# A change to a kernel

A Trainium2 kernel in raw Bass. Each change is traced through the code before it is run; then its result is given, and at the end why.

## The inputs

From the reference program:

~~~python
kernel_name = 'mk_conv_preact_d2_conv_nchw64_r2_66e8d2'
~~~

The reference program's inputs, by name, type and shape:

~~~text
x: float32 [16, 32, 64, 64]
L0_conv_w: float32 [32, 32, 3, 3]
L0_conv_b: float32 [32]
L0_conv_w_child: float32 [32, 32, 3, 3]
L0_conv_b_child: float32 [32]
L0_conv_gate: float32 [1]
L1_conv_dictionary: float32 [512, 256]
~~~

## The kernel

This version passes the check below. Parts that the changes do not touch are left out, as marked.

~~~python
import numpy as np
import concourse.bass as bass
import concourse.mybir as mybir
from contextlib import ExitStack
F32 = mybir.dt.float32
BF16 = mybir.dt.bfloat16
U32 = mybir.dt.uint32
ALU = mybir.AluOpType
ACT = mybir.ActivationFunctionType
AX = mybir.AxisListType
def build_program(nc, x_in, w_in, b_in, wc_in, bc_in, gate_in, dict_in, out):
    IMAGES, C, H, W = x_in.shape
    P = 128
    ATOM_DIM, ATOMS = dict_in.shape
    PATCH = 4
    GR = H // PATCH
    PIX = GR * W
    PAD_W = W + 2
    STEPS = 5
    IMG_R = 4
    ROUNDS = IMAGES // IMG_R
    TILES = 4
    CHUNKS = ATOMS // P
    TAPS = 9
    HALF = PIX // 2
    GN_EPS = 1e-5
    DIAG_EPS = 1e-5
    SCALE_EPS = 1e-5
    NORM_EPS = 1e-10
    JUNK = 6
    ctx = ExitStack()
    with ctx:
        def sb(name, shape, dt=F32):
            return ctx.enter_context(nc.sbuf_tensor(name, shape, dt))
        def sem(name):
            return ctx.enter_context(nc.semaphore(name))
        gram_dram = nc.dram_tensor("gram", [ATOMS, ATOMS], F32, kind="Internal").ap()
        ident = sb("ident", [P, P])
        ones = sb("ones", [P, P])
        same_channel = sb("same_channel", [P, P])
        center = sb("center", [P, P])
        iota = sb("iota", [P, ATOMS])
        rank = sb("rank", [P, 8])
        w_taps = sb("w_taps", [P, 3, P])
        w_mid = sb("w_mid", [P, IMG_R, P])
# ... lines 46 to 52 left out
        xa = sb("xa", [P, IMG_R, GR + 1, PAD_W])
        bn_x = sb("bn_x", [P, IMG_R, 3, 6])
        bn_1 = sb("bn_1", [P, IMG_R, 2, 6])
# ... lines 56 to 61 stand in the diff
        rows = [sb(f"rows{s}", [P, STEPS - 1, TILES, ATOMS]) for s in range(2)]
        diag = [sb(f"diag{s}", [P, TILES, STEPS - 1, P]) for s in range(2)]
        junk = sb("junk", [P, JUNK, ATOMS], BF16)
        top = [sb(f"top{s}", [P, TILES, 8]) for s in range(2)]
        top_i = [sb(f"top_i{s}", [P, TILES, 8], U32) for s in range(2)]
        enc = [sb(f"enc{s}", [P, TILES, 8]) for s in range(2)]
        free = [sb(f"free{s}", [P, TILES, 8, STEPS - 1]) for s in range(2)]
        keep = [sb(f"keep{s}", [P, TILES, 8]) for s in range(2)]
        best = [sb(f"best{s}", [P, TILES], U32) for s in range(2)]
        idx_u = [sb(f"idx_u{s}", [P, STEPS, TILES], U32) for s in range(2)]
        idx = [sb(f"idx{s}", [P, TILES, STEPS]) for s in range(2)]
        h_at = [sb(f"h_at{s}", [P, TILES]) for s in range(2)]
        g_at = [sb(f"g_at{s}", [P, TILES, STEPS - 1]) for s in range(2)]
        n_inv = [sb(f"n_inv{s}", [P, TILES, STEPS, STEPS]) for s in range(2)]
        prod = [sb(f"prod{s}", [P, TILES, STEPS - 1, STEPS - 1]) for s in range(2)]
        w_vec = [sb(f"w_vec{s}", [P, TILES, STEPS - 1]) for s in range(2)]
        a_vec = [sb(f"a_vec{s}", [P, TILES, STEPS - 1]) for s in range(2)]
        aw = [sb(f"aw{s}", [P, TILES, STEPS - 1]) for s in range(2)]
        d_neg = [sb(f"d_neg{s}", [P, TILES]) for s in range(2)]
        d_k = [sb(f"d_k{s}", [P, TILES]) for s in range(2)]
        rd = [sb(f"rd{s}", [P, TILES, STEPS]) for s in range(2)]
        c_neg = [sb(f"c_neg{s}", [P, TILES]) for s in range(2)]
        dx = [sb(f"dx{s}", [P, TILES, STEPS]) for s in range(2)]
# ... lines 85 to 95 stand in the diff
        h = [ctx.enter_context(nc.psum_tensor(f"h{s}", [P, TILES, ATOMS], F32)) for s in range(2)]
        conv_ps = ctx.enter_context(nc.psum_tensor("conv_ps", [P, 2, HALF], F32))
        back_ps = [ctx.enter_context(nc.psum_tensor(f"back_ps{b}", [P, 2, 2 * P], F32)) for b in range(2)]
# ... lines 99 to 111 left out
        d_t_ps = sem("d_t_ps")
        d_t_done = sem("d_t_done")
# ... lines 114 to 128 stand in the diff
        y_stats_ps = sem("y_stats_ps")
        y_var = sem("y_var")
        y_root = sem("y_root")
        y_params = sem("y_params")
# ... lines 133 to 136 left out
        rows_in = [[sem(f"rows_in{s}_{j}") for j in range(STEPS - 1)] for s in range(2)]
        dx_ready = [sem(f"dx_ready{s}") for s in range(2)]
# ... lines 139 to 150 stand in the diff
        block = ctx.enter_context(nc.Block())
        held = {eng: sem(f"held_{name}") for name, eng in (('pool', nc.gpsimd), ('pe', nc.tensor), ('act', nc.scalar), ('dve', nc.vector))}
        def hold(eng, signal, value):
            eng.wait_ge(signal, value)
            eng.sem_inc(held[eng], 1)
        @block.sync
        def _(sp):
            for i, (w_d, b_d) in enumerate([(w_in, b_in), (wc_in, bc_in)]):
                for q in range(PATCH):
                    part = slice(q * C, (q + 1) * C)
# ... lines 161 to 209 stand in the diff
            def step(ins):
                nonlocal n
                n += 1
                ins.then_inc(pool_step, 1)
                pool.wait_ge(pool_step, n)
            step(nc.gpsimd.memset(ident[:, :], 0.0))
            step(nc.gpsimd.memset(same_channel[:, :], 0.0))
            step(nc.gpsimd.memset(center[:, :], 0.0))
# ... lines 218 to 230 stand in the diff
                for t in range(TILES):
# ... lines 232 to 258 stand in the diff
        def _(pe):
            def mm(dst, lhs, rhs, start, stop, skip=False):
                return nc.tensor.matmul(dst, lhs, rhs, start=start, stop=stop, skip_group_check=skip)
            pe.sem_inc(coef_t_ps, 1)
            pe.wait_ge(const_done, 1)
            pe.wait_ge(w_sum_ready, 1)
            mm(conv_ps[:, 0, 0:2], ones[:, :], w_sum[:, :], True, True).then_inc(w_sum_ps, 1)
# ... lines 266 to 268 left out
            last.then_inc(d_sq_ps, 1)
            def x_sums(f):
                pe.wait_ge(x_stats, f + 1)
                mm(conv_ps[:, 0, 0:2 * IMG_R], same_channel[:, :], st_x[:, :, :].rearrange("p m a -> p (m a)"),
                   True, True).then_inc(x_stats_ps, 1)
# ... lines 274 to 280 left out
            last.then_inc(d_t_ps, 1)
            for k in range(CHUNKS):
                for c in range(PATCH):
                    last = mm(h[0][:, 2 * k, :], d_sb[:, c, k * P:(k + 1) * P], d_sb[:, c, :], c == 0, c == PATCH - 1)
            last.then_inc(gram_ps, 1)
            def y_sums(f):
                pe.wait_ge(y_stats, f + 1)
# ... lines 288 to 310 stand in the diff
                    pe.wait_ge(h_read[s], STEPS * f)
                for t in range(TILES):
                    zt = z[:, 2 * s + t // 2, t % 2 * HALF:(t % 2 + 1) * HALF].rearrange("p (n c) -> p c n", c=PATCH)
                    for c in range(PATCH):
                        last = mm(h[s][:, t, :], zt[:, c, :], d_sb[:, c, :], t % 2 == 0 and c == 0, c == PATCH - 1, True)
                    if t % 2:
                        last.then_inc(h_ready[s], 1)
            def update(r, s, k):
                pe.wait_ge(rows_in[s][k], 16 * TILES * (r + 1))
                for t in range(TILES):
                    pe.wait_ge(diag_ready[s], TILES * (r * (STEPS - 1) + k) + t + 1)
                    for j in range(k + 1):
                        last = mm(h[s][:, t, :], diag[s][:, t, j, :], rows[s][:, j, t, :], False, j == k, True)
                    if t % 2:
                        last.then_inc(h_ready[s], 1)
            def back(r, s):
# ... lines 327 to 338 stand in the diff
                        for c2 in range(2):
                            c = 2 * half + c2
                            if isinstance(n, int):
# ... lines 342 to 348 left out
                        last.then_inc(recon_ps, 1)
# ... lines 350 to 353 left out
            pe.wait_ge(d_t_done, 1)
            for s in range(2):
# ... lines 356 to 365 stand in the diff
                        update(r, s, k)
                        if front:
# ... lines 368 to 382 left out
        def _(act):
            act.wait_ge(w_loaded, 16 * (4 * PATCH + 1))
            nc.scalar.activation(gate[:, 1:2], gate[:, 0:1], ACT.Sigmoid).then_inc(gate_done, 1)
            act.wait_ge(d_loaded, 16 * PATCH)
            nc.scalar.activation(d_tmp[:, :, :], d_sb[:, :, :], ACT.Square).then_inc(d_sq, 1)
            act.wait_ge(d_nrm, 1)
            nc.scalar.activation(d_norm[:, 1, :], d_norm[:, 0, :], ACT.Sqrt).then_inc(d_root, 1)
            def root(ready, done, which, f):
                act.wait_ge(ready, f + 1)
                nc.scalar.activation(gn[:, which, 5, :], gn[:, which, 4, :], ACT.Sqrt).then_inc(done, 1)
# ... lines 393 to 400 stand in the diff
                n = IMG_R * f + m
                hold(act, conv_done, 2 * n + 2)
                for b in range(2):
                    nc.scalar.activation(image_of(x1, n)[:, b * HALF:(b + 1) * HALF], conv_ps[:, b, :], ACT.Identity,
                                         bias=gn[:, 0, 10, m:m + 1]).then_inc(x1_done, 1)
            def norm_y(f, m):
                n = IMG_R * f + m
                if m == 0:
                    act.wait_ge(y_params, f + 1)
                    act.wait_ge(x1_done, 2 * IMG_R * (f + 1))
# ... lines 411 to 414 left out
            def scores(r, s, k):
                for b in range(2):
                    act.wait_ge(h_ready[s], 2 * (STEPS * r + k) + b + 1)
                    if b == 0 and not (isinstance(r, int) and r == 0 and k == 0):
                        act.wait_ge(h_read[s], STEPS * r + k)
                    nc.scalar.activation(score[s][:, 2 * b:2 * b + 2, :], h[s][:, 2 * b:2 * b + 2, :], ACT.Abs
                                         ).then_inc(score_ready[s], 1)
            def diags(r, s, k):
                act.wait_ge(dx_ready[s], (STEPS - 1) * r + k + 1)
                if not (isinstance(r, int) and r == 0 and k == 0):
                    act.wait_ge(h_ready[s], 2 * (STEPS * r + k) + 2)
                for t in range(TILES):
                    for j in range(k + 1):
                        last = nc.scalar.activation(diag[s][:, t, j, :], ident[:, :], ACT.Copy, scale=dx[s][:, t, j:j + 1])
                    last.then_inc(diag_ready[s], 1)
            def out_back(r, s):
                for i in range(2):
# ... lines 432 to 442 stand in the diff
            for k in range(CHUNKS):
# ... lines 444 to 453 stand in the diff
            for s in range(2):
                scores(0, s, 0)
# ... lines 456 to 493 stand in the diff
                        norm_y(f, m)
                    scores(f, 0, 0)
                    scores(f, 1, 0)
                out_back(r, 0)
# ... lines 498 to 502 left out
        def _(dve):
            v = nc.vector
            n = 0
# ... lines 506 to 521 stand in the diff
                step(v.memset(rank[:, c:c + 1], 1024.0 * (8 - c)))
            for s in range(2):
                step(v.memset(n_inv[s][:, :, :, :], 0.0))
                step(v.memset(rd[s][:, :, :], 1.0))
            sync()
            for s in range(2):
                for k in range(STEPS):
# ... lines 529 to 535 stand in the diff
                    g += rows_
                sync()
                step(v.bn_aggr(out=st_x[:, m, :], in_=bn_x[:, m, :, :]))
            def to_moments(st, done, which):
                sync()
                step(v.tensor_tensor(gn[:, which, 0, :], st[:, :, 0], st[:, :, 0], ALU.mult))
                sync()
                n_before = n
                step(v.tensor_tensor(st[:, :, 1], st[:, :, 1], gn[:, which, 0, :], ALU.add))
                sync()
                dve.sem_inc(done, 1)
# ... lines 547 to 557 left out
            def norm_params(f, which, root_done, done):
                g = gn[:, which]
                dve.wait_ge(root_done, f + 1)
                step(v.reciprocal(g[:, 6, :], g[:, 5, :]))
                sync()
                step(v.tensor_tensor(g[:, 6, :], g[:, 6, :], g[:, 4, :], ALU.mult))
                sync()
                step(v.tensor_tensor(g[:, 7, :], g[:, 5, :], g[:, 6, :], ALU.add))
                sync()
                step(v.tensor_scalar(g[:, 7, :], g[:, 7, :], 0.5, None, ALU.mult))
                sync()
                step(v.reciprocal(g[:, 8, :], g[:, 7, :]))
                step(v.tensor_scalar(g[:, 10, :], g[:, 1, :], b_eff[:, 0:1], None, ALU.add))
# ... lines 571 to 586 stand in the diff
                src = x1[:, n_img, :] if isinstance(n_img, int) else x1[:, bass.ds(n_img, 1), :].rearrange("p a n -> p (a n)")
                for b in range(2):
# ... lines 589 to 693 stand in the diff
            dve.sem_inc(w_sum_ready, 1)
# ... lines 695 to 713 left out
            step(v.scalar_tensor_tensor(out=b_eff[:, :], in0=b_raw[:, 1:2], scalar=gate[:, 1:2], in1=b_raw[:, 0:1],
                                        op0=ALU.mult, op1=ALU.add))
            sync()
# ... lines 717 to 726 stand in the diff
            dve.sem_inc(w_ready, 1)
# ... lines 728 to 732 left out
            dve.sem_inc(d_nrm, 1)
# ... lines 734 to 745 left out
            for c in range(PATCH):
# ... lines 747 to 754 stand in the diff
            sync()
# ... lines 756 to 759 left out
            dve.sem_inc(gram_sb_done, 1)
# ... lines 761 to 764 left out
            norm_params(0, 1, y_root, y_params)
            def body(r, front):
# ... lines 767 to 820 stand in the diff
_INS = ['x', 'L0_conv_w', 'L0_conv_b', 'L0_conv_w_child', 'L0_conv_b_child', 'L0_conv_gate', 'L1_conv_dictionary']
def kernel(**inputs):
# ... lines 823 to 828 left out
    for name in _INS:
        a = _np.ascontiguousarray(inputs[name])
        arrays[f"in_{name}"] = a
        args.append(nc.dram_tensor(f"in_{name}", a.shape, _mybir.dt.from_np(a.dtype), kind="ExternalInput").ap())
# ... lines 833 to 836 left out
~~~

## The check

Each version is built for the chip and then run in the instruction-level simulator with its race detector on. The run must end, and the outputs must be finite and agree with the reference within bounds. A version can fail by a data race, a semaphore race, a deadlock, NaN or inf, wrong values, a read of memory that it has not written, or a refusal by the build. The simulator fills memory that was never written with NaN and refuses most reads of bytes that still belong to an earlier tile.

## Change 1, to the kernel above

~~~diff
--- before.py
+++ after.py
@@ -56,6 +56,7 @@
         st_x = sb("st_x", [P, IMG_R, 2])
         st_1 = sb("st_1", [P, IMG_R, 2])
         gn = sb("gn", [P, 2, 12, IMG_R])
+        xb = sb("xb", [P, 2, GR, PAD_W])
         x1 = sb("x1", [P, IMAGES, PIX])
         z = sb("z", [P, IMG_R, PIX])
         score = [sb(f"score{s}", [P, TILES, ATOMS]) for s in range(2)]
@@ -85,11 +86,10 @@
         x_neg = [sb(f"x_neg{s}", [P, TILES, STEPS]) for s in range(2)]
         picked = sb("picked", [P, TILES, STEPS, ATOMS])
         coef_t = sb("coef_t", [P, CHUNKS, 2 * P])
-        y = sb("y", [P, 2, PIX])
         w_raw = z[:, 0, 0:2 * C * TAPS].rearrange("p (i n) -> p i n", i=2)
         w_tmp = z[:, 1, 0:3 * C * TAPS].rearrange("p (i n) -> p i n", i=3)
-        d_tmp = y[:, 0, :].rearrange("p (c a) -> p c a", a=ATOMS)
-        d_norm = y[:, 1, :].rearrange("p (c a) -> p c a", a=ATOMS)
+        d_tmp = x1[:, IMAGES - 1, :].rearrange("p (c a) -> p c a", a=ATOMS)
+        d_norm = x1[:, IMAGES - 2, :].rearrange("p (c a) -> p c a", a=ATOMS)
         w_t = z[:, 2, 0:TAPS * C].rearrange("p (t c) -> p t c", c=C)
         gram = coef_t[:, :, :]
         iota_i = junk[:, 0:2, :].rearrange("p a n -> p (a n)").bitcast(U32)
@@ -114,15 +114,15 @@
         gram_ps = sem("gram_ps")
         gram_sb_done = sem("gram_sb_done")
         gram_stored = sem("gram_stored")
-        x_loaded = [sem(f"x_loaded{m}") for m in range(IMG_R)]
+        xa_loaded = [sem(f"xa_loaded{m}") for m in range(IMG_R)]
+        xb_loaded = [sem(f"xb_loaded{m}") for m in range(2)]
         x_stats = sem("x_stats")
         x_stats_ps = sem("x_stats_ps")
         x_var = sem("x_var")
         x_root = sem("x_root")
         x_params = sem("x_params")
         x_normed = sem("x_normed")
-        conv_in = sem("conv_in")
-        conv_turn = sem("conv_turn")
+        w_mid_ready = sem("w_mid_ready")
         conv_done = sem("conv_done")
         x1_done = sem("x1_done")
         y_stats = sem("y_stats")
@@ -139,12 +139,11 @@
         diag_ready = [sem(f"diag_ready{s}") for s in range(2)]
         h_read = [sem(f"h_read{s}") for s in range(2)]
         picked_ready = sem("picked_ready")
-        coef_ready = sem("coef_ready")
         coef_t_ps = sem("coef_t_ps")
         coef_t_done = sem("coef_t_done")
         recon_ps = sem("recon_ps")
         y_done = sem("y_done")
-        y_stored = [sem(f"y_stored{m}") for m in range(IMG_R)]
+        y_stored = sem("y_stored")
         dve_step = sem("dve_step")
         pool_step = sem("pool_step")
         act_step = sem("act_step")
@@ -161,49 +160,55 @@
                     sp.dma_start(w_raw[part, i, :], w_d.rearrange("o i a b -> o (i a b)")).then_inc(w_loaded, 16)
                     sp.dma_start(b_raw[part, i:i + 1], b_d.rearrange("(o i) -> o i", i=1)).then_inc(w_loaded, 16)
             sp.dma_start(gate[:, 0:1], gate_in.rearrange("(a b) -> a b", a=1).to_broadcast([P, 1])).then_inc(w_loaded, 16)
-            def load(f, m):
-                if isinstance(f, int):
-                    src = x_in[IMG_R * f + m]
-                else:
-                    src = x_in[bass.ds(IMG_R * f + m, 1)].rearrange("a c r w -> (a c) r w")
-                sp.dma_start(xa[0:C, m, 1:GR + 1, 1:W + 1], src[:, PATCH - 1:H:PATCH, :]).then_inc(x_loaded[m], 16)
-                for q in range(1, PATCH):
-                    sp.dma_start(xa[q * C:(q + 1) * C, m, 0:GR, 1:W + 1],
-                                 src[:, q - 1:H:PATCH, :]).then_inc(x_loaded[m], 16)
-            for m in range(IMG_R):
-                sp.sem_inc(y_stored[m], 16 * PATCH)
+            def source(n):
+                return x_in[n] if isinstance(n, int) else x_in[bass.ds(n, 1)].rearrange("a c r w -> (a c) r w")
+            def load_a(n, m):
+                src = source(n)
+                for q in range(PATCH - 1):
+                    sp.dma_start(xa[q * C:(q + 1) * C, m, 0:GR, 1:W + 1], src[:, q:H:PATCH, :]).then_inc(xa_loaded[m], 16)
+                sp.dma_start(xa[3 * C:4 * C, m, 1:GR + 1, 1:W + 1], src[:, PATCH - 1:H:PATCH, :]).then_inc(xa_loaded[m], 16)
+            def load_b(n, m):
+                src = source(n)
+                for q in range(PATCH - 1):
+                    sp.dma_start(xb[q * C:(q + 1) * C, m % 2, 0:GR, 1:W + 1], src[:, q + 1:H:PATCH, :]).then_inc(xb_loaded[m % 2], 16)
+                sp.dma_start(xb[3 * C:4 * C, m % 2, 0:GR - 1, 1:W + 1], src[:, PATCH:H:PATCH, :]).then_inc(xb_loaded[m % 2], 16)
             sp.wait_ge(pads_zero, 1)
-            load(0, 0)
-            load(0, 1)
+            load_a(0, 0)
+            load_a(1, 1)
             d_view = dict_in.rearrange("(c r x) a -> r c (x a)", r=PATCH, x=PATCH)
             for q in range(PATCH):
                 sp.dma_start(d_sb[q * C:(q + 1) * C, :, :].rearrange("p x a -> p (x a)"), d_view[q]).then_inc(d_loaded, 16)
-            load(0, 2)
-            load(0, 3)
+            load_a(2, 2)
+            load_a(3, 3)
+            load_b(0, 0)
+            load_b(1, 1)
             sp.wait_ge(gram_sb_done, 1)
             sp.dma_start(gram_dram.rearrange("(k p) a -> p k a", p=P), gram[:, :, :]).then_inc(gram_stored, 16)
-            def loads_ahead(f):
+            def loads_ahead(f, more=True):
                 for m in range(IMG_R):
-                    sp.wait_ge(conv_done, 2 * (IMG_R * (f - 1) + m) + 2)
-                    load(f, m)
+                    n = IMG_R * f + m
+                    if more or m + 2 < IMG_R:
+                        sp.wait_ge(conv_done, 2 * n + 2)
+                        load_b(n + 2, m)
+                    if more:
+                        load_a(n + IMG_R, m)
             def stores(r):
                 for m in range(IMG_R):
-                    sp.wait_ge(y_done, 2 * (IMG_R * r + m) + 4)
-                    if isinstance(r, int):
-                        dst = out[IMG_R * r + m]
-                    else:
-                        dst = out[bass.ds(IMG_R * r + m, 1)].rearrange("a c r w -> (a c) r w")
+                    n = IMG_R * r + m
+                    sp.wait_ge(y_done, 2 * n + 4)
+                    dst = out[n] if isinstance(n, int) else out[bass.ds(n, 1)].rearrange("a c r w -> (a c) r w")
                     for q in range(PATCH):
-                        sp.dma_start(dst[:, q:H:PATCH, :],
-                                     y[q * C:(q + 1) * C, m % 2, :].rearrange("p (g w) -> p g w", w=W)).then_inc(y_stored[m], 16)
-            loads_ahead(1)
+                        part = slice(q * C, (q + 1) * C)
+                        src = x1[part, n, :] if isinstance(n, int) else x1[part, bass.ds(n, 1), :].rearrange("p a n -> p (a n)")
+                        sp.dma_start(dst[:, q:H:PATCH, :], src.rearrange("p (g w) -> p g w", w=W)).then_inc(y_stored, 16)
+            loads_ahead(0)
             with sp.Fori(0, ROUNDS - 2) as r:
-                loads_ahead(r + 2)
+                loads_ahead(r + 1)
                 stores(r)
+            loads_ahead(ROUNDS - 1, False)
             stores(ROUNDS - 2)
             stores(ROUNDS - 1)
-            for m in range(IMG_R):
-                sp.wait_ge(y_stored[m], 16 * PATCH * (ROUNDS + 1))
+            sp.wait_ge(y_stored, 16 * PATCH * IMAGES)
         @block.gpsimd
         def _(pool):
             n = 0
@@ -218,13 +223,13 @@
             step(nc.gpsimd.memset(ones[:, :], 1.0))
             step(nc.gpsimd.iota(iota_i[:, :], pattern=[[1, ATOMS]], base=0, channel_multiplier=0))
             def put_ones(t, offset):
-                step(nc.gpsimd.affine_select(out=t[:, :], in_=t[:, :], compare_op=ALU.not_equal, fill=1.0,
-                                             base=-offset, pattern=[[1, P]], channel_multiplier=-1))
-            put_ones(ident, 0)
+                step(nc.gpsimd.affine_select(out=t, in_=t, compare_op=ALU.not_equal, fill=1.0,
+                                             base=-offset, pattern=[[1, t.shape[1]]], channel_multiplier=-1))
+            put_ones(ident[:, :], 0)
             for q in range(1 - PATCH, PATCH):
-                put_ones(same_channel, q * C)
-            put_ones(center, -C)
-            put_ones(center, P - C)
+                put_ones(same_channel[:, :], q * C)
+            put_ones(center[:, 0:P // 2], 0)
+            put_ones(center[:, P // 2:P], -C)
             nc.gpsimd.tensor_copy(iota[:, :], iota_i[:, :]).then_inc(const_done, 1)
             def gather(r, s, k):
                 hold(pool, idx_ready[s], (STEPS - 1) * r + k + 1)
@@ -232,27 +237,11 @@
                     pool.indirect_dma_start(out=rows[s][:, k, t, :], out_offset=None, in_=gram_dram[:, :],
                                             in_offset=bass.IndirectOffsetOnAxis(ap=idx_u[s][:, k, t:t + 1], axis=0)
                                             ).then_inc(rows_in[s][k], 16)
-            pool_base = n
-            def sum_picked(r, s):
-                for t in range(TILES):
-                    i = 4 * (TILES * s + t)
-                    pool.wait_ge(picked_ready, TILES * (2 * r + s) + t + 1)
-                    base = pool_base + 8 * 4 * r + i
-                    nc.gpsimd.tensor_tensor(picked[:, t, 0, :], picked[:, t, 0, :], picked[:, t, 1, :], ALU.add).then_inc(pool_step, 1)
-                    nc.gpsimd.tensor_tensor(picked[:, t, 2, :], picked[:, t, 2, :], picked[:, t, 3, :], ALU.add).then_inc(pool_step, 1)
-                    pool.wait_ge(pool_step, base + 2)
-                    nc.gpsimd.tensor_tensor(picked[:, t, 0, :], picked[:, t, 0, :], picked[:, t, 2, :], ALU.add).then_inc(pool_step, 1)
-                    pool.wait_ge(pool_step, base + 3)
-                    nc.gpsimd.tensor_tensor(picked[:, t, 0, :], picked[:, t, 0, :], picked[:, t, 4, :], ALU.add).then_inc(pool_step, 1)
-                    pool.wait_ge(pool_step, base + 4)
-                    pool.sem_inc(coef_ready, 1)
             pool.wait_ge(gram_stored, 16)
             def body(r):
                 for k in range(STEPS - 1):
                     for s in range(2):
                         gather(r, s, k)
-                for s in range(2):
-                    sum_picked(r, s)
             with pool.Fori(0, ROUNDS) as r:
                 body(r)
         @block.tensor
@@ -288,23 +277,19 @@
                 mm(conv_ps[:, 0, 0:2 * IMG_R], same_channel[:, :], st_1[:, :, :].rearrange("p m a -> p (m a)"),
                    True, True).then_inc(y_stats_ps, 1)
             def conv(f, m):
-                hold(pe, conv_in, IMG_R * f + m + 1)
-                if not (isinstance(f, int) and f == 0 and m == 0):
-                    hold(pe, x1_done, 2 * (IMG_R * f + m))
-                lo, hi = slice(0, P // 2), slice(P // 2, P)
-                for turn in range(2):
+                n = IMG_R * f + m
+                hold(pe, x_normed, n + 1)
+                hold(pe, w_mid_ready, f + 1)
+                for b in range(2):
+                    if not (isinstance(f, int) and f == 0 and m == 0):
+                        hold(pe, x1_done, 2 * n - 1 + b)
                     for i, kx in enumerate((0, 2, 1)):
                         wk = w_mid[:, m, :] if kx == 1 else w_taps[:, kx, :]
-                        blocks = [(lo, lo, turn, 0), (lo, hi, turn, 1), (hi, lo, 1 - turn, 0), (hi, hi, 1 - turn, 0)]
-                        for rows_in_, rows_out, b, shift in blocks:
-                            g0 = b * GR // 2 + shift
-                            last = mm(conv_ps[rows_out, b, :], wk[rows_in_, rows_out],
-                                      xa[rows_in_, m, g0:g0 + GR // 2, kx:kx + W],
-                                      i == 0 and turn == 0, i == 2 and turn == 1, True)
-                    if turn == 0:
-                        last.then_inc(conv_turn, 1)
-                        hold(pe, conv_turn, IMG_R * f + m + 1)
-                last.then_inc(conv_done, 2)
+                        rows_ = slice(b * GR // 2, (b + 1) * GR // 2)
+                        for half, src in enumerate((xa[:, m], xb[:, m % 2])):
+                            part = slice(half * P // 2, (half + 1) * P // 2)
+                            last = mm(conv_ps[part, b, :], wk[:, part], src[:, rows_, kx:kx + W], i == 0, i == 2, True)
+                    last.then_inc(conv_done, 1)
             def correlate(f, s):
                 pe.wait_ge(z_done, IMG_R * f + 2 * s + 2)
                 if not (isinstance(f, int) and f == 0):
@@ -327,12 +312,13 @@
                 for i in range(2):
                     m = 2 * s + i
                     n = IMG_R * r + m
-                    pe.wait_ge(coef_ready, TILES * (2 * r + s) + 2 * i + 2)
+                    pe.wait_ge(picked_ready, TILES * (2 * r + s) + 2 * i + 2)
                     pe.wait_ge(y_done, 2 * n + 2)
                     for k in range(CHUNKS):
                         for t in range(2):
-                            last = nc.tensor.transpose(back_ps[0][:, k, t * P:(t + 1) * P],
-                                                       picked[:, 2 * i + t, 0, k * P:(k + 1) * P], ident[:, :])
+                            for j in range(STEPS):
+                                last = mm(back_ps[0][:, k, t * P:(t + 1) * P], picked[:, 2 * i + t, j, k * P:(k + 1) * P],
+                                          ident[:, :], k + t + j == 0, j == STEPS - 1, True)
                     last.then_inc(coef_t_ps, 1)
                     pe.wait_ge(coef_t_done, n + 1)
                     for half in (1, 0):
@@ -356,10 +342,10 @@
                 correlate(0, s)
             def body(r, front):
                 f = r + 1
+                if front:
+                    x_sums(f)
                 update(r, 0, 0)
                 update(r, 1, 0)
-                if front:
-                    x_sums(f)
                 m = 0
                 for k in (1, 2):
                     for s in range(2):
@@ -393,8 +379,14 @@
             def norm_x(f, m):
                 if m == 0:
                     act.wait_ge(x_params, f + 1)
-                nc.scalar.activation(xa[:, m, :, 1:W + 1], xa[:, m, :, 1:W + 1], ACT.Identity,
-                                     bias=gn[:, 0, 9, m:m + 1], scale=gn[:, 0, 8, m:m + 1]).then_inc(x_normed, 1)
+                act.wait_ge(xb_loaded[m % 2], 16 * PATCH * (2 * f + m // 2 + 1))
+                bias, scale = gn[:, 0, 9, m:m + 1], gn[:, 0, 8, m:m + 1]
+                inner = slice(0, (PATCH - 1) * C)
+                for part in (xa[:, m, 1:GR], xa[inner, m, 0:1], xb[:, m % 2, 0:GR - 1], xb[inner, m % 2, GR - 1:GR]):
+                    n_part = part.shape[0]
+                    last = nc.scalar.activation(part[:, :, 1:W + 1], part[:, :, 1:W + 1], ACT.Identity,
+                                                bias=bias[0:n_part], scale=scale[0:n_part])
+                last.then_inc(x_normed, 1)
             def image_of(t, n):
                 return t[:, n, :] if isinstance(n, int) else t[:, bass.ds(n, 1), :].rearrange("p a n -> p (a n)")
             def out_conv(f, m):
@@ -432,11 +424,10 @@
                     n = IMG_R * r + 2 * s + i
                     act.wait_ge(coef_t_ps, n + 2)
                     nc.scalar.activation(coef_t[:, :, :], back_ps[0][:, :, :], ACT.Copy, scale=-1.0).then_inc(coef_t_done, 1)
-                    act.wait_ge(y_stored[2 * (1 - s) + i], 16 * PATCH * (r + s + 1))
+                    dst = image_of(x1, n).rearrange("p (n c) -> p c n", c=PATCH)
                     for q, half in enumerate((1, 0)):
                         act.wait_ge(recon_ps, 2 * n + q + 1)
-                        nc.scalar.activation(y[:, i, :].rearrange("p (n c) -> p c n", c=PATCH)[:, 2 * half:2 * half + 2, :],
-                                             back_ps[half][:, :, :], ACT.Copy).then_inc(y_done, 1)
+                        nc.scalar.activation(dst[:, 2 * half:2 * half + 2, :], back_ps[half][:, :, :], ACT.Copy).then_inc(y_done, 1)
             act.sem_inc(y_done, 2)
             root(x_var, x_root, 0, 0)
             act.wait_ge(d_t_ps, 1)
@@ -444,10 +435,12 @@
                 last = nc.scalar.activation(d_t[:, k, :, :].rearrange("p c n -> p (c n)"),
                                             back_ps[k][:, :, :].rearrange("p a n -> p (a n)"), ACT.Copy)
             last.then_inc(d_t_done, 1)
-            for m in range(IMG_R):
-                norm_x(0, m)
+            norm_x(0, 0)
+            norm_x(0, 1)
             for m in range(IMG_R):
                 out_conv(0, m)
+                if m + 2 < IMG_R:
+                    norm_x(0, m + 2)
             root(y_var, y_root, 1, 0)
             for m in range(IMG_R):
                 norm_y(0, m)
@@ -456,38 +449,40 @@
             def body(r, front):
                 f = r + 1
                 diags(r, 0, 0)
+                scores(r, 0, 1)
+                if front:
+                    root(x_var, x_root, 0, f)
                 diags(r, 1, 0)
-                scores(r, 0, 1)
-                if front:
-                    root(x_var, x_root, 0, f)
                 scores(r, 1, 1)
+                if front:
+                    norm_x(f, 0)
                 diags(r, 0, 1)
-                if front:
-                    norm_x(f, 0)
+                scores(r, 0, 2)
+                if front:
                     norm_x(f, 1)
                 diags(r, 1, 1)
-                scores(r, 0, 2)
                 if front:
                     out_conv(f, 0)
                 scores(r, 1, 2)
                 if front:
                     norm_x(f, 2)
+                diags(r, 0, 2)
+                if front:
+                    out_conv(f, 1)
+                scores(r, 0, 3)
+                if front:
                     norm_x(f, 3)
-                diags(r, 0, 2)
-                if front:
-                    out_conv(f, 1)
                 diags(r, 1, 2)
-                scores(r, 0, 3)
                 if front:
                     out_conv(f, 2)
                 scores(r, 1, 3)
                 diags(r, 0, 3)
                 if front:
                     out_conv(f, 3)
+                scores(r, 0, 4)
+                if front:
+                    root(y_var, y_root, 1, f)
                 diags(r, 1, 3)
-                scores(r, 0, 4)
-                if front:
-                    root(y_var, y_root, 1, f)
                 scores(r, 1, 4)
                 if front:
                     for m in range(IMG_R):
@@ -506,16 +501,25 @@
             def step(ins):
                 nonlocal n
                 n += 1
-                return ins.then_inc(dve_step, 1)
+                ins.then_inc(dve_step, 1)
+                return n
+            def after(count):
+                dve.wait_ge(dve_step, count)
             def sync():
-                dve.wait_ge(dve_step, n)
+                after(n)
             def restart():
                 nonlocal n
                 sync()
                 dve.sem_clear(dve_step)
                 n = 0
+            for t in (xa, xb):
+                step(v.memset(t[:, :, :, 0:1], 0.0))
+                step(v.memset(t[:, :, :, W + 1:W + 2], 0.0))
             for m in range(IMG_R):
-                step(v.memset(xa[:, m, :, :], 0.0))
+                step(v.memset(xa[3 * C:4 * C, m, 0, :], 0.0))
+                step(v.memset(xa[:, m, GR, :], 0.0))
+            for m in range(2):
+                step(v.memset(xb[3 * C:4 * C, m, GR - 1, :], 0.0))
             sync()
             dve.sem_inc(pads_zero, 1)
             for c in range(8):
@@ -529,7 +533,7 @@
                     step(v.memset(n_inv[s][:, :, k, k:k + 1], 1.0))
             step(v.memset(w_taps[:, :, :], 0.0))
             def x_statistics(f, m):
-                dve.wait_ge(x_loaded[m], 16 * PATCH * (f + 1))
+                dve.wait_ge(xa_loaded[m], 16 * PATCH * (f + 1))
                 g = 0
                 for i, rows_ in enumerate((6, 6, 5)):
                     step(v.bn_stats(out=bn_x[:, m, i, :], in_=xa[:, m, g:g + rows_, 1:W + 1]))
@@ -571,16 +575,12 @@
                 sync()
                 v.scalar_tensor_tensor(out=g[:, 9, :], in0=g[:, 1, :], scalar=-1.0, in1=g[:, 8, :],
                                        op0=ALU.mult, op1=ALU.mult).then_inc(done, 1)
-            def conv_operands(f, m):
-                dve.wait_ge(x_normed, IMG_R * f + m + 1)
-                step(v.memset(xa[0:C, m, 0, 1:W + 1], 0.0))
-                step(v.memset(xa[C:2 * C, m, GR, 1:W + 1], 0.0))
-                step(v.memset(xa[2 * C:3 * C, m, GR, 1:W + 1], 0.0))
-                step(v.memset(xa[3 * C:4 * C, m, GR, 1:W + 1], 0.0))
-                step(v.scalar_tensor_tensor(out=w_mid[:, m, :], in0=center[:, :], scalar=gn[:, 0, 7, m:m + 1],
-                                            in1=w_taps[:, 1, :], op0=ALU.mult, op1=ALU.add))
-                sync()
-                dve.sem_inc(conv_in, 1)
+            def middle_weights(f):
+                for m in range(IMG_R):
+                    c = step(v.scalar_tensor_tensor(out=w_mid[:, m, :], in0=center[:, :], scalar=gn[:, 0, 7, m:m + 1],
+                                                    in1=w_taps[:, 1, :], op0=ALU.mult, op1=ALU.add))
+                after(c)
+                dve.sem_inc(w_mid_ready, 1)
             def y_statistics(f, m):
                 n_img = IMG_R * f + m
                 dve.wait_ge(x1_done, 2 * n_img + 2)
@@ -589,105 +589,130 @@
                     step(v.bn_stats(out=bn_1[:, m, b, :], in_=src[:, b * HALF:(b + 1) * HALF]))
                 sync()
                 step(v.bn_aggr(out=st_1[:, m, :], in_=bn_1[:, m, :, :]))
-            def scan(r, s, k):
+            def scan(r, s, k, other=iter(())):
+                first = []
                 for t in range(TILES):
                     if t % 2 == 0:
                         hold(dve, score_ready[s], 2 * (STEPS * r + k) + t // 2 + 1)
-                    step(v.max(out=top[s][:, t, :], in_=score[s][:, t, :]))
+                    first.append(step(v.max(out=top[s][:, t, :], in_=score[s][:, t, :])))
+                    next(other, None)
                 for t in range(TILES):
-                    dve.wait_ge(dve_step, n - TILES + 1)
+                    after(first[t])
                     step(v.max_index(out=top_i[s][:, t, :], in_max=top[s][:, t, :], in_values=score[s][:, t, :]))
+                    next(other, None)
+                    next(other, None)
+                for _ in other:
+                    pass
             def select(r, s, k):
                 sync()
                 if k == 0:
                     step(v.memset(x_neg[s][:, :, 1:STEPS], 0.0))
                     step(v.tensor_copy(idx_u[s][:, 0, :], top_i[s][:, :, 0]))
-                    step(v.tensor_copy(idx[s][:, :, 0], top_i[s][:, :, 0]))
-                    sync()
+                    c = step(v.tensor_copy(idx[s][:, :, 0], top_i[s][:, :, 0]))
                 else:
                     by_rank = rank[:, :].rearrange("p (a c) -> p a c", a=1).to_broadcast([P, TILES, 8])
-                    step(v.tensor_tensor(enc[s][:, :, :], top_i[s][:, :, :], by_rank, ALU.add))
                     if k == 1:
                         step(v.tensor_tensor(keep[s][:, :, :], top_i[s][:, :, :],
                                              idx[s][:, :, 0:1].to_broadcast([P, TILES, 8]), ALU.not_equal))
+                        c = step(v.tensor_tensor(enc[s][:, :, :], top_i[s][:, :, :], by_rank, ALU.add))
                     else:
                         i8 = top_i[s][:, :, :].rearrange("p t (c a) -> p t c a", a=1).to_broadcast([P, TILES, 8, k])
                         old = idx[s][:, :, 0:k].rearrange("p t (a j) -> p t a j", a=1).to_broadcast([P, TILES, 8, k])
-                        step(v.tensor_tensor(free[s][:, :, :, 0:k], i8, old, ALU.not_equal))
-                        sync()
-                        step(v.tensor_reduce(keep[s][:, :, :], free[s][:, :, :, 0:k], AX.X, ALU.min))
-                    sync()
-                    step(v.tensor_tensor(enc[s][:, :, :], enc[s][:, :, :], keep[s][:, :, :], ALU.mult))
-                    sync()
-                    step(v.tensor_reduce(best[s][:, :], enc[s][:, :, :], AX.X, ALU.max))
-                    sync()
-                    step(v.tensor_scalar(idx_u[s][:, k, :], best[s][:, :], 1023, None, ALU.bitwise_and))
-                    sync()
-                    step(v.tensor_copy(idx[s][:, :, k], idx_u[s][:, k, :]))
-                    sync()
+                        c = step(v.tensor_tensor(free[s][:, :, :, 0:k], i8, old, ALU.not_equal))
+                        step(v.tensor_tensor(enc[s][:, :, :], top_i[s][:, :, :], by_rank, ALU.add))
+                        after(c)
+                        c = step(v.tensor_reduce(keep[s][:, :, :], free[s][:, :, :, 0:k], AX.X, ALU.min))
+                    after(c)
+                    c = step(v.tensor_tensor(enc[s][:, :, :], enc[s][:, :, :], keep[s][:, :, :], ALU.mult))
+                    after(c)
+                    c = step(v.tensor_reduce(best[s][:, :], enc[s][:, :, :], AX.X, ALU.max))
+                    after(c)
+                    c = step(v.tensor_scalar(idx_u[s][:, k, :], best[s][:, :], 1023, None, ALU.bitwise_and))
+                    after(c)
+                    c = step(v.tensor_copy(idx[s][:, :, k], idx_u[s][:, k, :]))
+                after(c)
                 if k < STEPS - 1:
                     dve.sem_inc(idx_ready[s], 1)
+            junk_n = [0]
             def pick(s, t, k, source, dst):
                 if junk_n[0] >= JUNK:
-                    dve.wait_ge(dve_step, n - JUNK + 1)
+                    after(junk_c[junk_n[0] % JUNK])
+                junk_c[junk_n[0] % JUNK] = step(v.scalar_tensor_tensor(
+                    out=junk[:, junk_n[0] % JUNK, :], in0=iota[:, :], scalar=idx[s][:, t, k:k + 1],
+                    in1=source, op0=ALU.is_equal, op1=ALU.mult, accum_out=dst))
                 junk_n[0] += 1
-                step(v.scalar_tensor_tensor(out=junk[:, junk_n[0] % JUNK, :], in0=iota[:, :], scalar=idx[s][:, t, k:k + 1],
-                                            in1=source, op0=ALU.is_equal, op1=ALU.mult, accum_out=dst))
-            junk_n = [0]
-            def extract(r, s, k):
-                for t in range(TILES):
-                    pick(s, t, k, h[s][:, t, :], h_at[s][:, t:t + 1])
+            junk_c = [0] * JUNK
+            def extract(r, s, k, other=iter(())):
                 for j in range(k):
                     if j == k - 1:
                         dve.wait_ge(rows_in[s][j], 16 * TILES * (r + 1))
                     for t in range(TILES):
                         pick(s, t, k, rows[s][:, j, t, :], g_at[s][:, t, j:j + 1])
-                sync()
-                dve.sem_inc(h_read[s], 1)
+                        next(other, None)
+                for t in range(TILES):
+                    pick(s, t, k, h[s][:, t, :], h_at[s][:, t:t + 1])
+                    next(other, None)
+                for _ in other:
+                    pass
             def solve(r, s, k):
                 T = TILES
+                sync()
+                dve.sem_inc(h_read[s], 1)
                 if k > 0:
                     g_b = g_at[s][:, :, 0:k].rearrange("p t (a j) -> p t a j", a=1).to_broadcast([P, T, k, k])
-                    step(v.tensor_tensor(prod[s][:, :, 0:k, 0:k], n_inv[s][:, :, 0:k, 0:k], g_b, ALU.mult))
-                    sync()
-                    step(v.tensor_reduce(w_vec[s][:, :, 0:k], prod[s][:, :, 0:k, 0:k], AX.X, ALU.add))
-                    sync()
-                    step(v.tensor_tensor(a_vec[s][:, :, 0:k], w_vec[s][:, :, 0:k], rd[s][:, :, 0:k], ALU.mult))
-                    sync()
-                    step(v.tensor_tensor(aw[s][:, :, 0:k], a_vec[s][:, :, 0:k], w_vec[s][:, :, 0:k], ALU.mult))
+                    c = step(v.tensor_tensor(prod[s][:, :, 0:k, 0:k], n_inv[s][:, :, 0:k, 0:k], g_b, ALU.mult))
+                    yield
+                    after(c)
+                    c = step(v.tensor_reduce(w_vec[s][:, :, 0:k], prod[s][:, :, 0:k, 0:k], AX.X, ALU.add))
+                    yield
+                    after(c)
+                    c = step(v.tensor_tensor(a_vec[s][:, :, 0:k], w_vec[s][:, :, 0:k], rd[s][:, :, 0:k], ALU.mult))
+                    yield
+                    after(c)
+                    c = step(v.tensor_tensor(aw[s][:, :, 0:k], a_vec[s][:, :, 0:k], w_vec[s][:, :, 0:k], ALU.mult))
                     a_b = a_vec[s][:, :, 0:k].rearrange("p t (a i) -> p t a i", a=1).to_broadcast([P, T, k, k])
-                    step(v.tensor_tensor(prod[s][:, :, 0:k, 0:k],
-                                         n_inv[s][:, :, 0:k, 0:k].rearrange("p t i j -> p t j i"), a_b, ALU.mult))
-                    sync()
-                    step(v.tensor_reduce(d_neg[s][:, :], aw[s][:, :, 0:k], AX.X, ALU.add, negate=True))
-                    step(v.tensor_reduce(n_inv[s][:, :, k, 0:k], prod[s][:, :, 0:k, 0:k], AX.X, ALU.add, negate=True))
-                    sync()
-                    step(v.tensor_scalar(d_k[s][:, :], d_neg[s][:, :], 1.0, DIAG_EPS, ALU.add, ALU.max))
-                    sync()
-                    step(v.reciprocal(rd[s][:, :, k], d_k[s][:, :]))
-                    sync()
-                step(v.scalar_tensor_tensor(out=c_neg[s][:, :], in0=h_at[s][:, :], scalar=-1.0, in1=rd[s][:, :, k],
-                                            op0=ALU.mult, op1=ALU.mult))
-                sync()
+                    c2 = step(v.tensor_tensor(prod[s][:, :, 0:k, 0:k],
+                                              n_inv[s][:, :, 0:k, 0:k].rearrange("p t i j -> p t j i"), a_b, ALU.mult))
+                    yield
+                    after(c)
+                    c = step(v.tensor_reduce(d_neg[s][:, :], aw[s][:, :, 0:k], AX.X, ALU.add, negate=True))
+                    after(c2)
+                    c2 = step(v.tensor_reduce(n_inv[s][:, :, k, 0:k], prod[s][:, :, 0:k, 0:k], AX.X, ALU.add, negate=True))
+                    yield
+                    after(c)
+                    c = step(v.tensor_scalar(d_k[s][:, :], d_neg[s][:, :], 1.0, DIAG_EPS, ALU.add, ALU.max))
+                    yield
+                    after(c)
+                    c = step(v.reciprocal(rd[s][:, :, k], d_k[s][:, :]))
+                    yield
+                    after(c)
+                c = step(v.scalar_tensor_tensor(out=c_neg[s][:, :], in0=h_at[s][:, :], scalar=-1.0, in1=rd[s][:, :, k],
+                                                op0=ALU.mult, op1=ALU.mult))
+                yield
+                after(c)
                 c_b = c_neg[s][:, :].rearrange("p (t a) -> p t a", a=1).to_broadcast([P, T, k + 1])
-                step(v.tensor_tensor(dx[s][:, :, 0:k + 1], n_inv[s][:, :, k, 0:k + 1], c_b, ALU.mult))
-                sync()
+                c = step(v.tensor_tensor(dx[s][:, :, 0:k + 1], n_inv[s][:, :, k, 0:k + 1], c_b, ALU.mult))
+                yield
+                after(c)
                 if k < STEPS - 1:
                     dve.sem_inc(dx_ready[s], 1)
                 if k == 0:
                     step(v.tensor_copy(x_neg[s][:, :, 0], dx[s][:, :, 0]))
                 else:
                     step(v.tensor_tensor(x_neg[s][:, :, 0:k + 1], x_neg[s][:, :, 0:k + 1], dx[s][:, :, 0:k + 1], ALU.add))
-            def scatter(r, s):
+            def scatter(r, s, other=iter(())):
                 sync()
                 for t in range(TILES):
                     if t % 2 == 0:
                         dve.wait_ge(coef_t_ps, IMG_R * r + 1 + (0 if s == 0 else t // 2 + 1))
                     for j in range(STEPS):
-                        last = step(v.tensor_scalar(picked[:, t, j, :], iota[:, :], idx[s][:, t, j:j + 1],
-                                                    x_neg[s][:, t, j:j + 1], ALU.is_equal, ALU.mult))
-                    sync()
+                        c = step(v.tensor_scalar(picked[:, t, j, :], iota[:, :], idx[s][:, t, j:j + 1],
+                                                 x_neg[s][:, t, j:j + 1], ALU.is_equal, ALU.mult))
+                        next(other, None)
+                    after(c)
                     dve.sem_inc(picked_ready, 1)
+                for _ in other:
+                    pass
             dve.wait_ge(w_loaded, 16 * (4 * PATCH + 1))
             step(v.tensor_reduce(w_sum[:, :], w_raw[:, :, :], AX.X, ALU.add, apply_absolute_value=True))
             sync()
@@ -717,10 +742,11 @@
             for tap in range(TAPS):
                 step(v.transpose(w_t[:, tap, :], w_tmp[:, 2, :].rearrange("p (i t) -> p t i", t=TAPS)[:, tap, :]))
             sync()
-            for q in range(PATCH):
-                for p in range(PATCH):
-                    ky = (q - p) % PATCH
-                    if ky < 3:
+            for p in range(PATCH):
+                held_rows = (0, 1, 2, -1) if p < 2 else (1, 2, 3, 4)
+                for q in range(PATCH):
+                    ky = held_rows[q] - p + 1
+                    if 0 <= ky < 3:
                         part = slice(q * C, (q + 1) * C)
                         step(v.tensor_copy(w_taps[part, :, p * C:(p + 1) * C], w_t[part, 3 * ky:3 * ky + 3, :]))
             sync()
@@ -747,8 +773,7 @@
                 step(v.tensor_tensor(d_sb[:, c, :], d_sb[:, c, :], d_norm[:, 2, :], ALU.mult))
             sync()
             dve.sem_inc(d_ready, 1)
-            for m in range(IMG_R):
-                conv_operands(0, m)
+            middle_weights(0)
             dve.wait_ge(gram_ps, 1)
             for k in range(CHUNKS):
                 step(v.tensor_copy(gram[:, k, :], h[0][:, 2 * k, :]))
@@ -767,54 +792,38 @@
                 f = r + 1
                 restart()
                 junk_n[0] = 0
-                scan(r, 0, 0)
-                select(r, 0, 0)
-                scan(r, 1, 0)
-                extract(r, 0, 0)
-                solve(r, 0, 0)
-                select(r, 1, 0)
-                extract(r, 1, 0)
-                solve(r, 1, 0)
-                if front:
-                    for m in range(IMG_R):
-                        x_statistics(f, m)
-                    to_moments(st_x, x_stats, 0)
-                for k in range(1, STEPS):
-                    scan(r, 0, k)
+                nothing = iter(())
+                for k in range(STEPS):
+                    scan(r, 0, k, solve(r, 1, k - 1) if k else nothing)
                     if front and k == 1:
                         variance(f, 0, x_stats_ps, x_var, 1.0 * (GR + 1) * W)
                     if front and k == 4:
+                        y_statistics(f, 3)
+                        to_moments(st_1, y_stats, 1)
+                    select(r, 0, k)
+                    if front and k == 0:
+                        for m in range(IMG_R):
+                            x_statistics(f, m)
+                        to_moments(st_x, x_stats, 0)
+                    extract(r, 0, k, nothing)
+                    if front and k == 1:
+                        norm_params(f, 0, x_root, x_params)
+                        middle_weights(f)
+                    if front and k == 3:
+                        y_statistics(f, 1)
+                    scan(r, 1, k, solve(r, 0, k))
+                    if front and k == 4:
                         variance(f, 1, y_stats_ps, y_var, 1.0 * PIX)
-                    select(r, 0, k)
+                    select(r, 1, k)
+                    if front and k == 3:
+                        y_statistics(f, 2)
+                    extract(r, 1, k, nothing)
+                    if front and k == 4:
+                        norm_params(f, 1, y_root, y_params)
                     if front and k == 2:
                         y_statistics(f, 0)
-                    scan(r, 1, k)
-                    if front and k == 1:
-                        norm_params(f, 0, x_root, x_params)
-                    if front and k == 2:
-                        conv_operands(f, 2)
-                        conv_operands(f, 3)
-                    if front and k == 3:
-                        y_statistics(f, 2)
-                    extract(r, 0, k)
-                    if front and k == 4:
-                        norm_params(f, 1, y_root, y_params)
-                    solve(r, 0, k)
-                    if front and k == 2:
-                        y_statistics(f, 1)
-                    if front and k == 3:
-                        y_statistics(f, 3)
-                        to_moments(st_1, y_stats, 1)
-                    if k == STEPS - 1:
-                        scatter(r, 0)
-                    select(r, 1, k)
-                    extract(r, 1, k)
-                    if front and k == 1:
-                        conv_operands(f, 0)
-                        conv_operands(f, 1)
-                    solve(r, 1, k)
-                    if k == STEPS - 1:
-                        scatter(r, 1)
+                scatter(r, 0, solve(r, 1, STEPS - 1))
+                scatter(r, 1)
             with dve.Fori(0, ROUNDS - 1) as r:
                 body(r, True)
             body(ROUNDS - 1, False)
~~~

### Trace

1. Hunks in order.
- Buffers: `xb` added, `y` dropped; `d_tmp` and `d_norm` move to `x1[:, IMAGES - 1]` and `x1[:, IMAGES - 2]`.
- Semaphores: `xa_loaded`, `xb_loaded`, `w_mid_ready` and a single `y_stored` come; `x_loaded`, `conv_in`, `conv_turn`, `coef_ready` go.
- SP: `load_a`, `load_b`, `loads_ahead`, and `stores` from `x1`.
- Pool: `center` in halves; `sum_picked` removed.
- PE: `conv` reads `xa` and `xb`; `back` sums `picked` in PSUM; `x_sums` moves ahead of the updates.
- ACT: four-part `norm_x`, `out_back` into `x1`, a new body order.
- DVE: pad memsets, `after`, generator `solve`, new weight rows, `middle_weights`, a new body order.

2. Space. With C=32, W=64, GR=16, `y` gave back 2*1024*4 = 8192 bytes and `xb` takes 2*16*66*4 = 8448. Growth is 256 bytes. Some allocations are left out, so the total cannot be formed.

3. Loads. Does `xb_loaded[m % 2]` count correctly? `load_b(0,0)` gives slot 0 the value 64, and `norm_x(0,0)` waits 16*4*1 = 64. `norm_x(0,2)` waits 128, met by `load_b(2,0)`, issued after `conv_done >= 2`. For f=1, m=0 the wait is 64*3 = 192, met by `load_b(4,2)`, issued after `conv_done >= 6`. `load_a(4,0)` overwrites `xa[0]` only after `conv_done >= 2`, hence after its last matmul. The last call, with `more=False`, loads b for m=0 and 1 only. The counts close.

4. Rows and weights. `xa` holds image rows 0,1,2,-1 and `xb` rows 1,2,3,4, matching `held_rows`. For p=0, q=3: ky = -1-0+1 = 0, right. For p=2, q=0: ky = 1-2+1 = 0, right. `center[:, 64:128]` has its ones at partition x+32, where `xb` keeps row 2 (q=1), right for p=2. The zero rows, `xa[96:128, m, 0]` and `xb[96:128, m, 15]`, are skipped by `inner` in `norm_x`. Row 16 of `xa` is not read by the conv rows 0..15. Closed.

5. Conv PSUM. Image n, b=0 waits `x1_done >= 2n-1`, the read of bank 0 of image n-1; b=1 waits 2n. The two halves write different quadrants, so each `start` clears only its own bits, as the Trainium skill's PSUM page gives it (the zero region is bank by quadrant). `w_mid` is rewritten by `middle_weights(f)` after `y_statistics` of round f-1 waited `x1_done`, so after those matmuls. Closed.

6. `back`. `picked[:, .., j, chunk]` against `ident` gives the transpose, and five j add up. `back_ps[0]` is 2*256*4 = 2048 bytes, one bank. Only k=t=j=0 starts; the other columns find clear bits and overwrite, then accumulate. The same page names this idiom. `scatter` for s=1, t=0 waits `coef_t_ps >= 4r+2`, which is the initial 1 plus image 4r. Closed.

7. Pad memsets. `step(v.memset(t[:, :, :, 0:1], 0.0))` and `step(v.memset(xa[3 * C:4 * C, m, 0, :], 0.0))` overlap at column 0 with no wait between; the same happens with column W+1, with row GR and in `xb`. Is that a race? Both run on DVE and write 0.0. The Trainium skill's VectorE page says DRAIN is not a visibility fence for a read after a write, but does not say that two writes land out of order. `pick` does keep a wait between two writes of one `junk` slot. This remains a possible race report, not a certain one.

8. Interleaved `solve`. `other` advances after a `max`. The first `next` runs `sync()` and `dve.sem_inc(h_read[s], 1)`, and later links wait on their own `c`. `prod` is rewritten only after `after(c)` on `a_vec`, which follows the reduce of the old `prod`. `x_neg` is followed by the `sync()` in `scatter` or in the next `solve`. Does `scan(r,0,1)` get its score? `dx_ready[0]` for k=0 comes from `solve(r,0,0)` inside `scan(r,1,0)`, earlier on DVE. Yes.

9. Early moves on PE and ACT. `x_sums(f)` waits `x_stats`, raised by `to_moments` at k=0 after `select(r,0,0)`, before anything that needs `update(r,0,0)`. `root(x_var, x_root, 0, f)` stands after `scores(r,0,1)`. DVE raises `x_var` right after `scan(r,0,1)`, which needs only `scores(r,0,1)`. No cycle.

10. The same test for `y_var`. After the change ACT runs `scores(r, 0, 4)`, `root(y_var, y_root, 1, f)`, `diags(r, 1, 3)`, `scores(r, 1, 4)`. `root` does `act.wait_ge(ready, f + 1)`; at r=0, f=1 it needs `y_var >= 2`. Setup supplied one, for f=0. The second comes from `variance(f, 1, y_stats_ps, y_var, 1.0 * PIX)`.

11. Where does DVE reach it? At k=4 the order is `scan(r, 0, k, solve(r, 1, k - 1))`, `to_moments(st_1, y_stats, 1)`, `select(r, 0, k)`, `extract(r, 0, k, nothing)`, `scan(r, 1, k, solve(r, 0, k))`, and only then `variance(f, 1, ...)`. The first act of `scan(0,1,4)` is `hold(dve, score_ready[s], 2 * (STEPS * r + k) + t // 2 + 1)`: `score_ready[1] >= 9`. Rounds k=0..3 gave 8. The ninth is `scores(0,1,4)` on ACT, which stands behind the blocked `root`. Its input also needs `update(0,1,3)` on PE, which waits for `diag_ready[1]` from `diags(0,1,3)`, behind the same `root`.

12. Can anything else break it? The body of `variance` is left out, but its call carries `y_var`, and the only call with `y_var` printed in the body is the one after `scan(r,1,4)`. ACT's waits stop its one instruction stream, so `scores(0,1,4)` cannot overtake. In the old order `variance` followed `scan(r, 0, k)`, which `scores(r,0,4)` alone served. The change moved it past the second scan without moving `root`. The cycle is ACT root -> `y_var` -> DVE scan -> `score_ready[1]` -> ACT scores.

13. Remaining places. `y_stored` is waited once, at 64*IMAGES, its full sum. `out_back` overwrites `x1[n]` after its statistics and `norm_y` of the earlier round. `d_norm` is used in setup, before the last images of `x1` are written.

14. Weighing. The cycle of steps 10 to 12 holds on every schedule in the first trip of the loop. The overlapping memsets come earlier, but a report there is only possible. The forecast is that the run stops with ACT waiting on `y_var` and DVE on `score_ready[1]`.

Verdict before the run: it deadlocks (chance of passing: 4 in 100).

### Result

The version failed with a data race.

~~~text
RaceCondition: Single-core race (core 0)
WRITE(xa) without proper synchronization with prior op WRITE(xa) which is DVE instruction #1, but this WRITE is only synchronized with DVE instructions through #0.
Prior Instruction I-2440 : DVE Memset out=[dt.float32@xa_set:[[4488, 128], [66, 68]]] mode=Const constant=0  update:S[dve_step]++1
Current Instruction I-2444 : DVE Memset out=[dt.float32@xa_set+430848:[[4488, 32], [1, 66]]] mode=Const constant=0  update:S[dve_step]++1
~~~

## Trying a fix

Step 7 found it: I-2440 (#1) is the column-0 memset of `xa`, I-2444 the row-0 one on partitions 96 to 127; no wait separates them. One `sync()` after the column loop covers all rows, `xb` included. Steps 10 to 12's cycle lies behind; `root` must follow `scores(r, 1, 4)`.

~~~diff
--- before.py
+++ after.py
@@ -481,9 +481,8 @@
                     out_conv(f, 3)
                 scores(r, 0, 4)
-                if front:
-                    root(y_var, y_root, 1, f)
                 diags(r, 1, 3)
                 scores(r, 1, 4)
                 if front:
+                    root(y_var, y_root, 1, f)
                     for m in range(IMG_R):
                         norm_y(f, m)
@@ -516,4 +515,5 @@
                 step(v.memset(t[:, :, :, 0:1], 0.0))
                 step(v.memset(t[:, :, :, W + 1:W + 2], 0.0))
+            sync()
             for m in range(IMG_R):
                 step(v.memset(xa[3 * C:4 * C, m, 0, :], 0.0))
~~~

The wait at `dve_step` 4 orders all column memsets before the row memsets, which are mutually disjoint. ACT now issues `scores(r, 1, 4)` before waiting on `y_var`, so `scan(r, 1, 4)` can finish and `variance` can run; `norm_y` still follows `root`. No count or space changes. The remaining risk is the left-out PE position of `y_sums`, because `to_moments` now waits for `scan(r, 0, 4)`, and a later race that the early stop hid. Passing is likelier than not. Chance of passing: 73 in 100.

The patched version passed the check.

The pass confirms that ordering the column writes before the row writes ends the report, in `xb` too; the patched version was not run on a chip. The added `sync()` is real order, but leaves the same zeros. Moving `root` breaks the cycle of steps 10 to 12 and keeps the new place of `variance`; it gives up only the early root. No run met that deadlock, and none tested either hunk alone.

## Why change 1 failed

The rule comes from the message: a VectorE write over bytes that an earlier VectorE write covers needs between them a wait that covers the earlier one, or an explicit drain, even with equal values. Before the change, each `xa[:, m, :, :]` memset had its own image, so nothing overlapped. Only the checker objects here: both writes put 0.0, so either order leaves the same bytes, and the later `sync()` before `dve.sem_inc(pads_zero, 1)` covers them all.

The trace in hindsight. Step 7 found the very pair, then closed with "a possible race report, not a certain one", and step 14 placed the deadlock above it. The assumption left unchecked was that a write after a write on one engine with the same value might be excused. The memsets run unconditionally before anything that could block, so the report comes on every schedule. The code pointed that way: `pick` waits with `after(junk_c[junk_n[0] % JUNK])` before rewriting a `junk` slot that holds only discarded output. The Trainium skill's VectorE page shows a read after a write on this engine coming back stale without a wait; this checker asks for a wait between two writes as well.

The cycle of steps 10 to 12 holds on recount of the printed lines, with the body of `variance` left out, though no run reached it. One remark in step 12 is false: the change did move `root`, from after `diags(r, 1, 3)` to before it, but it still stands between `scores(r, 0, 4)` and `scores(r, 1, 4)`, so the cycle is the same.

To carry over. When two VectorE writes meet on the same bytes, as the column and row memsets that replace one full memset do, check that a wait between them covers the earlier one, since this checker reports two such unordered writes even when both store zero. Rank such a setup overlap ahead of a deadlock in the later loop.
